# Two-layer modulated deformable convolution with group norm, batch norm and residuals

A Trainium2 kernel in raw Bass, and a series of changes to it. Each change is traced through the code, then its result is given.

The kernel runs a sequence of phases, each an engine block with its own buffers and semaphores: constants, input statistics, group norm, weight splitting, output scaling, a prepare phase, coordinates, sampling, then, in the layer without running statistics, batch norm and residual. In `phase_prepare` each block of `RB` rows is loaded into `raw`, normalised into `xn`, split into fp16 halves `xh` and `xl`, transposed through PSUM into `stage` for the corner table, and convolved for the offsets. In `phase_sample` each step gathers four corners per pixel into one of three `G` slots, mixes them into `acc`, transposes them into `ps_t`, splits them into `sh_` and `sl_`, and accumulates one tap in `ps_o`. Most buffers exist twice, chosen by step parity. Semaphores count finished steps, many of them opened at 1 or more so that waits such as `n` or `n + 2` name a definite step.

## The inputs

The reference program's inputs, by name, type and shape:

~~~text
x: float32 [2, 256, 96, 96]
L0_conv_w_off: float32 [27, 256, 3, 3]
L0_conv_b_off: float32 [27]
L0_conv_w_dcn: float32 [256, 256, 3, 3]
L0_conv_b_dcn: float32 [256]
L0_conv_gamma: float32 [256]
L0_conv_beta: float32 [256]
L1_conv_w_off: float32 [27, 256, 3, 3]
L1_conv_b_off: float32 [27]
L1_conv_w_dcn: float32 [256, 256, 3, 3]
L1_conv_b_dcn: float32 [256]
L1_conv_gamma: float32 [256]
L1_conv_beta: float32 [256]
L1_conv_bn_mean: float32 [256]
L1_conv_bn_var: float32 [256]
~~~

## The kernel

This version passes the check below.

~~~python
import concourse.bass as bass
from concourse import mybir
from contextlib import ExitStack
F32 = mybir.dt.float32
F16 = mybir.dt.float16
I32 = mybir.dt.int32
U32 = mybir.dt.uint32
ALU = mybir.AluOpType
ACT = mybir.ActivationFunctionType
AX = mybir.AxisListType.X
P = 128
TAPS = 9
OFFS = 27
OPAD = 32
RB = 4
TILE = 128
MACRO = 4
MPX = TILE * MACRO
CORNERS = 4
SLOTS = 3
GN_EPS = 1e-5
BN_EPS = 1e-5
WRANGE = 64.0
GROUP = 8
class Shapes:
    def __init__(self, x):
        self.B, self.C, self.H, self.W = x.shape
        self.KC = self.C // P
        self.HW = self.H * self.W
        self.NB = self.H // RB
        self.BPX = RB * self.W
        self.BT = self.BPX // TILE
        self.NT = self.B * self.HW // TILE
        self.NM = self.NT // MACRO
        self.TH, self.TW = self.H + 1, self.W + 1
        self.CH = 1536 if self.HW % 3072 == 0 else 512
        self.NCH = self.HW // self.CH
        assert self.NB % 2 == 0 and self.NM % 2 == 0 and self.NCH % 2 == 0
        assert self.HW % MPX == 0 and self.BPX % TILE == 0 and self.W + 2 <= P
class Link:
    def __init__(self, eng, sem):
        self.eng, self.sem, self.at = eng, sem, 0
    def __call__(self, instruction):
        self.at += 1
        instruction.then_inc(self.sem, 1)
        self.eng.wait_ge(self.sem, self.at)
class Tools:
    def __init__(self, nc, sh, keep):
        self.nc, self.sh, self.keep = nc, sh, keep
    def sem(self, name):
        return self.keep.enter_context(self.nc.semaphore(name))
    def sb(self, name, shape, dt, stack=None):
        return (stack or self.keep).enter_context(self.nc.sbuf_tensor(name, shape, dt))
    def ps(self, name, shape, dt, stack):
        return stack.enter_context(self.nc.psum_tensor(name, shape, dt))
def newton_rsqrt(dve, link, v, root, out, tmp):
    link(dve.reciprocal(out, root))
    link(dve.tensor_tensor(tmp, out, out, ALU.mult))
    link(dve.tensor_tensor(tmp, tmp, v, ALU.mult))
    link(dve.tensor_scalar(tmp, tmp, -0.5, 1.5, ALU.mult, ALU.add))
    link(dve.tensor_tensor(out, out, tmp, ALU.mult))
def phase_constants(t, K, dram):
    nc, sh = t.nc, t.sh
    loaded, zero_ready, zeroed = t.sem("const_loaded"), t.sem("zero_ready"), t.sem("border_zeroed")
    rows = sh.TH
    with ExitStack() as st:
        zeros = t.sb("zeros", [P, 2 * sh.C], F32, st)
        block = st.enter_context(nc.Block())
        @block.vector
        def _(dve):
            dve.memset(zeros[:, :], 0.0).then_inc(zero_ready, 1)
        @block.sync
        def _(sp):
            n = 0
            for dst, src in ((K.ident, dram["ident"]), (K.gmat, dram["gmat"]), (K.fold, dram["fold"])):
                sp.dma_start(dst[:, :], src).then_inc(loaded, 16)
                n += 16
            sp.wait_ge(zero_ready, 1)
            z = 0
            for b in range(sh.B):
                tab = dram["table"][b * sh.TH * sh.TW:(b + 1) * sh.TH * sh.TW, :].rearrange(
                    "(y x) (s c) -> y x s c", x=sh.TW, c=sh.C)
                for slot, (dy, dx) in enumerate(((0, 0), (1, 0), (0, 1), (1, 1))):
                    sp.dma_start(tab[dy * sh.H, :, slot, :], zeros[0:sh.TW, 0:sh.C]).then_inc(zeroed, 16)
                    sp.dma_start(tab[1 - dy:1 - dy + sh.H, dx * sh.W, slot, :],
                                 zeros[0:sh.H, 0:sh.C]).then_inc(zeroed, 16)
                    z += 32
            sp.wait_ge(loaded, n)
            sp.wait_ge(zeroed, z)
    assert rows <= P
def phase_input_stats(t, K, x):
    nc, sh = t.nc, t.sh
    loaded = [t.sem(f"in_loaded{i}") for i in range(2)]
    used = t.sem("in_used")
    src = x.rearrange("b (k p) h w -> (b k) p (h w)", p=P)
    with ExitStack() as st:
        xin = [t.sb(f"stat_in{i}", [P, sh.CH], F32, st) for i in range(2)]
        block = st.enter_context(nc.Block())
        @block.sync
        def _(sp):
            with sp.Fori(0, sh.B * sh.KC) as bk:
                for c in range(sh.NCH):
                    sp.wait_ge(used, bk * sh.NCH + c)
                    sp.dma_start(xin[c % 2][:, :], src[bk, :, c * sh.CH:(c + 1) * sh.CH])\
                        .then_inc(loaded[c % 2], 16)
        @block.vector
        def _(dve):
            dve.sem_inc(used, 1)
            with dve.Fori(0, sh.B * sh.KC) as bk:
                for c in range(sh.NCH):
                    dve.wait_ge(loaded[c % 2], bk * (8 * sh.NCH) + 16 * (c // 2 + 1))
                    for j in range(sh.CH // 512):
                        i = dve.bn_stats(K.xstats[:, bk, c * (sh.CH // 512) + j, :],
                                         xin[c % 2][:, j * 512:(j + 1) * 512])
                    i.then_inc(used, 1)
def phase_group_norm(t, K, tag):
    nc, sh = t.nc, t.sh
    n = sh.B * sh.KC
    dve_step = t.sem(f"gn_step{tag}")
    mean_ready, mean_summed = t.sem(f"gn_mean_ready{tag}"), t.sem(f"gn_mean_summed{tag}")
    var_ready, var_summed = t.sem(f"gn_var_ready{tag}"), t.sem(f"gn_var_summed{tag}")
    root_asked, root_done = t.sem(f"gn_root_asked{tag}"), t.sem(f"gn_root_done{tag}")
    with ExitStack() as st:
        mv = t.sb(f"gn_mv{tag}", [P, n, 2], F32, st)
        mean = t.sb(f"gn_mean{tag}", [P, n], F32, st)
        dev = t.sb(f"gn_dev{tag}", [P, n], F32, st)
        gmean = t.sb(f"gn_gmean{tag}", [P, n], F32, st)
        var = t.sb(f"gn_var{tag}", [P, n], F32, st)
        root = t.sb(f"gn_root{tag}", [P, n], F32, st)
        tmp = t.sb(f"gn_tmp{tag}", [P, n], F32, st)
        ps_mean = t.ps(f"gn_ps_mean{tag}", [P, 512], F32, st)
        ps_var = t.ps(f"gn_ps_var{tag}", [P, 512], F32, st)
        block = st.enter_context(nc.Block())
        @block.vector
        def _(dve):
            link = Link(dve, dve_step)
            for i in range(n):
                link(dve.bn_aggr(mv[:, i, :], K.xstats[:, i, :, :].rearrange("p a b -> p (a b)")))
            dve.tensor_copy(mean[:, :], mv[:, :, 0]).then_inc(mean_ready, 1)
            dve.wait_ge(mean_summed, 1)
            link(dve.tensor_copy(gmean[:, :], ps_mean[:, 0:n]))
            link(dve.tensor_tensor(dev[:, :], mean[:, :], gmean[:, :], ALU.subtract))
            link(dve.tensor_tensor(dev[:, :], dev[:, :], dev[:, :], ALU.mult))
            dve.tensor_tensor(dev[:, :], dev[:, :], mv[:, :, 1], ALU.add).then_inc(var_ready, 1)
            dve.wait_ge(var_summed, 1)
            dve.tensor_scalar(var[:, :], ps_var[:, 0:n], GN_EPS, None, ALU.add).then_inc(root_asked, 1)
            dve.wait_ge(root_done, 1)
            newton_rsqrt(dve, link, var[:, :], root[:, :], K.gscale[:, :], tmp[:, :])
            link(dve.tensor_tensor(tmp[:, :], gmean[:, :], K.gscale[:, :], ALU.mult))
            dve.tensor_scalar(K.gshift[:, :], tmp[:, :], -1.0, None, ALU.mult)
        @block.tensor
        def _(pe):
            pe.wait_ge(mean_ready, 1)
            pe.matmul(ps_mean[:, 0:n], K.gmat[:, :], mean[:, :], start=True, stop=True).then_inc(mean_summed, 1)
            pe.wait_ge(var_ready, 1)
            pe.matmul(ps_var[:, 0:n], K.gmat[:, :], dev[:, :], start=True, stop=True).then_inc(var_summed, 1)
        @block.scalar
        def _(act):
            act.wait_ge(root_asked, 1)
            act.activation(root[:, :], var[:, :], ACT.Sqrt).then_inc(root_done, 1)
def phase_weights(t, K, w, tag):
    nc, sh = t.nc, t.sh
    nd, no = sh.KC * TAPS * sh.C, sh.KC * TAPS * OFFS
    wd_loaded, wo_loaded, small_loaded = (t.sem(f"{n}_loaded{tag}") for n in ("wd", "wo", "small"))
    dve_step = t.sem(f"w_step{tag}")
    max_ready, max_done = t.sem(f"w_max_ready{tag}"), t.sem(f"w_max_done{tag}")
    with ExitStack() as st:
        wd = t.sb(f"wd_raw{tag}", [P, nd], F32, st)
        wo = t.sb(f"wo_raw{tag}", [P, no], F32, st)
        amax = t.sb(f"w_amax{tag}", [P, 2], F32, st)
        gmax = t.sb(f"w_gmax{tag}", [P, 2], F32, st)
        inv = t.sb(f"w_inv{tag}", [P, 2], F32, st)
        block = st.enter_context(nc.Block())
        wo3 = wo[:, :].rearrange("p (a o) -> p a o", o=OFFS)
        @block.sync
        def _(sp):
            sp.dma_start(wd[:, :].rearrange("p (k n) -> p k n", k=sh.KC),
                         w["w_dcn"].rearrange("(k p) t o -> p k (t o)", p=P)).then_inc(wd_loaded, 16)
            sp.dma_start(wo[:, :].rearrange("p (k n) -> p k n", k=sh.KC),
                         w["w_off"].rearrange("(k p) t o -> p k (t o)", p=P)).then_inc(wo_loaded, 16)
            for j in range(sh.BT):
                sp.dma_start(K.boff[:, j, :], w["b_off"].rearrange("(a n) -> a n", a=1)
                             .to_broadcast([P, OFFS])).then_inc(small_loaded, 16)
            for i, name in enumerate(K.vec_names):
                sp.dma_start(K.vecs[:, i, :], w[name]).then_inc(small_loaded, 16)
            sp.wait_ge(small_loaded, 16 * (sh.BT + len(K.vec_names)))
        @block.vector
        def _(dve):
            link = Link(dve, dve_step)
            link(dve.memset(K.woh[:, :, :], 0.0))
            link(dve.memset(K.wol[:, :, :], 0.0))
            dve.wait_ge(wo_loaded, 16)
            dve.tensor_reduce(amax[:, 1:2], wo[:, :], AX, ALU.max, apply_absolute_value=True).then_inc(max_ready, 1)
            dve.wait_ge(wd_loaded, 16)
            dve.tensor_reduce(amax[:, 0:1], wd[:, :], AX, ALU.max, apply_absolute_value=True).then_inc(max_ready, 1)
            dve.wait_ge(max_done, 1)
            link(dve.tensor_scalar(K.unscale[:, :], gmax[:, :], 1e-30, 1.0 / WRANGE, ALU.max, ALU.mult))
            link(dve.reciprocal(inv[:, :], K.unscale[:, :]))
            link(dve.tensor_scalar(K.woh[:, :, 0:OFFS], wo3, inv[:, 1:2], None, ALU.mult))
            dve.scalar_tensor_tensor(K.wol[:, :, 0:OFFS], wo3, inv[:, 1:2], K.woh[:, :, 0:OFFS],
                                     ALU.mult, ALU.subtract)
            link(dve.tensor_scalar(K.wdh[:, :], wd[:, :], inv[:, 0:1], None, ALU.mult))
            dve.scalar_tensor_tensor(K.wdl[:, :], wd[:, :], inv[:, 0:1], K.wdh[:, :], ALU.mult, ALU.subtract)
        @block.gpsimd
        def _(pool):
            pool.wait_ge(max_ready, 2)
            pool.partition_all_reduce(gmax[:, :], amax[:, :], P, bass.bass_isa.ReduceOp.max).then_inc(max_done, 1)
def phase_prepare(t, K, x, table, tag):
    nc, sh = t.nc, t.sh
    NB, W, KC = sh.NB, sh.W, sh.KC
    HR = RB + 2
    raw_loaded = [t.sem(f"raw_loaded{i}{tag}") for i in range(2)]
    normed = t.sem(f"normed{tag}")
    high_done = t.sem(f"high_done{tag}")
    low_done = t.sem(f"low_done{tag}")
    turned = t.sem(f"turned{tag}")
    staged = t.sem(f"staged{tag}")
    written = [t.sem(f"tab_written{i}{tag}") for i in range(2)]
    conv_done = t.sem(f"off_conv{tag}")
    om_copied = t.sem(f"om_copied{tag}")
    om_turned = t.sem(f"om_turned{tag}")
    om_done = t.sem(f"om_done{tag}")
    pads = t.sem(f"pads{tag}")
    xsrc = x.rearrange("b (k p) h w -> b p k (h w)", p=P)
    tab = table.rearrange("(b y x) (s c) -> b y x s c", y=sh.TH, x=sh.TW, c=sh.C)
    with ExitStack() as st:
        raw = [t.sb(f"raw{i}{tag}", [P, KC, HR, W], F32, st) for i in range(2)]
        xn = [t.sb(f"xn{i}{tag}", [P, KC, HR, W], F32, st) for i in range(2)]
        xh = [t.sb(f"xh{i}{tag}", [P, KC, HR, W + 2], F16, st) for i in range(2)]
        xl = [t.sb(f"xl{i}{tag}", [P, KC, HR, W + 2], F16, st) for i in range(2)]
        stage = [t.sb(f"stage{i}{tag}", [W, RB, sh.C], F32, st) for i in range(2)]
        om_sb = [t.sb(f"om_sb{i}{tag}", [P, sh.BPX], F32, st) for i in range(2)]
        ps_x = [t.ps(f"ps_x{i}{tag}", [P, RB * sh.C], F32, st) for i in range(2)]
        ps_om = [t.ps(f"ps_om{i}{tag}", [P, 512], F32, st) for i in range(2)]
        ps_ot = [t.ps(f"ps_ot{i}{tag}", [P, 512], F32, st) for i in range(2)]
        block = st.enter_context(nc.Block())
        def blocks(eng, body):
            with eng.Fori(0, sh.B) as b:
                body(b * NB, b, 0, 0, 1, HR, True, False)
                with eng.Fori(0, NB // 2 - 1) as q:
                    for e in (1, 2):
                        body(b * NB + q * 2 + e, b, q * 2 + e, e % 2, 0, HR, False, False)
                body(b * NB + (NB - 1), b, NB - 1, 1, 0, HR - 1, False, True)
        @block.gpsimd
        def _(pool):
            def load(n, b, r, par, lo, hi, top, bottom):
                pool.wait_ge(normed, n)
                pool.dma_start(raw[par][:, :, lo:hi, :].rearrange("p k r w -> p k (r w)"),
                               xsrc[b, :, :, bass.ds(r * (RB * W) + (lo - 1) * W, (hi - lo) * W)])\
                    .then_inc(raw_loaded[par], 16)
            blocks(pool, load)
        @block.scalar
        def _(act):
            act.sem_inc(normed, 1)
            act.sem_inc(om_copied, 1)
            def copy_offsets(n, par):
                act.wait_ge(conv_done, n + 2)
                act.wait_ge(om_turned, n)
                act.activation(om_sb[par][:, :], ps_om[par][:, 0:sh.BPX], ACT.Copy).then_inc(om_copied, 1)
            def norm(n, b, r, par, lo, hi, top, bottom):
                act.wait_ge(raw_loaded[par], n * 8 + (16 - 8 * par))
                act.wait_ge(turned, n)
                act.wait_ge(low_done, n)
                act.nop(nofuse=True)
                for k in range(KC):
                    i = act.activation(xn[par][:, k, lo:hi, :], raw[par][:, k, lo:hi, :], ACT.Identity,
                                       bias=K.gshift[:, bass.ds(b * KC + k, 1)],
                                       scale=K.gscale[:, bass.ds(b * KC + k, 1)])
                i.then_inc(normed, 1)
                act.wait_ge(normed, n + 2)
                act.wait_ge(conv_done, n)
                for k in range(KC):
                    i = act.activation(xh[par][:, k, lo:hi, 1:W + 1], xn[par][:, k, lo:hi, :], ACT.Copy)
                i.then_inc(high_done, 1)
                if not top:
                    copy_offsets(n - 1, 1 - par)
                if bottom:
                    copy_offsets(n, par)
            blocks(act, norm)
        @block.vector
        def _(dve):
            dve.sem_inc(low_done, 1)
            dve.sem_inc(staged, 1)
            dve.sem_inc(om_done, 1)
            for par in range(2):
                for buf in (xh[par], xl[par]):
                    dve.memset(buf[:, :, :, 0:1], 0.0)
                    i = dve.memset(buf[:, :, :, W + 1:W + 2], 0.0)
            i.then_inc(pads, 1)
            dve.wait_ge(pads, 1)
            def store_offsets(n, b, r, par):
                dve.wait_ge(om_turned, n + 2)
                dve.scalar_tensor_tensor(
                    K.om[:, bass.ds(b * (sh.HW // TILE) + r * sh.BT, sh.BT), :],
                    ps_ot[par][:, 0:sh.BT * OPAD].rearrange("p (t o) -> p t o", o=OPAD)[:, :, 0:OFFS],
                    K.unscale[:, 1:2], K.boff[:, :, :], ALU.mult, ALU.add).then_inc(om_done, 1)
            def split_and_stage(n, b, r, par, lo, hi, top, bottom):
                dve.wait_ge(conv_done, n)
                if top:
                    dve.memset(xh[par][:, :, 0:1, :], 0.0)
                    dve.memset(xl[par][:, :, 0:1, :], 0.0)
                if bottom:
                    dve.memset(xh[par][:, :, HR - 1:HR, :], 0.0)
                    dve.memset(xl[par][:, :, HR - 1:HR, :], 0.0)
                dve.wait_ge(high_done, n + 1)
                for k in range(KC):
                    i = dve.tensor_tensor(xl[par][:, k, lo:hi, 1:W + 1], xn[par][:, k, lo:hi, :],
                                          xh[par][:, k, lo:hi, 1:W + 1], ALU.subtract)
                i.then_inc(low_done, 1)
                dve.wait_ge(turned, n + 2)
                dve.wait_ge(written[par], n * 32 - 32 * par)
                dve.tensor_copy(stage[par][:, :, :].rearrange("w r c -> w (r c)"), ps_x[par][0:W, :])\
                    .then_inc(staged, 1)
                if not top:
                    store_offsets(n - 1, b, r - 1, 1 - par)
                if bottom:
                    store_offsets(n, b, r, par)
            blocks(dve, split_and_stage)
        terms = [(k, tap) for k in range(KC) for tap in range(TAPS)]
        @block.tensor
        def _(pe):
            pe.sem_inc(turned, 1)
            pe.sem_inc(conv_done, 1)
            pe.sem_inc(om_turned, 1)
            pe.wait_ge(pads, 1)
            def turn_offsets(n, par):
                pe.wait_ge(om_copied, n + 2)
                pe.wait_ge(om_done, n)
                for j in range(sh.BT):
                    i = pe.matmul(ps_ot[par][:, j * OPAD:(j + 1) * OPAD], om_sb[par][:, j * TILE:(j + 1) * TILE],
                                  K.fold[:, :], start=True, stop=True)
                i.then_inc(om_turned, 1)
            def turn_and_convolve(n, b, r, par, lo, hi, top, bottom):
                pe.wait_ge(normed, n + 2)
                pe.wait_ge(staged, n)
                for row in range(RB):
                    for k in range(KC):
                        at = row * sh.C + k * P
                        i = pe.transpose(ps_x[par][0:W, at:at + P], xn[par][:, k, 1 + row, :], K.ident[:, :])
                i.then_inc(turned, 1)
                if not top:
                    turn_offsets(n - 1, 1 - par)
                pe.wait_ge(low_done, n + 2)
                pe.wait_ge(om_copied, n)
                for pas, (wt, xt) in enumerate(((K.woh, xh), (K.wol, xh), (K.woh, xl))):
                    for q, (k, tap) in enumerate(terms):
                        g = q % 4
                        ky, kx = tap // 3, tap % 3
                        i = pe.matmul(ps_om[par][g * OPAD:(g + 1) * OPAD, 0:sh.BPX],
                                      wt[:, k * TAPS + tap, :],
                                      xt[par][:, k, ky:ky + RB, kx:kx + W],
                                      start=(pas == 0 and q < 4), stop=(pas == 2 and q >= len(terms) - 4))
                i.then_inc(conv_done, 1)
                if bottom:
                    turn_offsets(n, par)
            blocks(pe, turn_and_convolve)
        @block.sync
        def _(sp):
            def write(n, b, r, par, lo, hi, top, bottom):
                sp.wait_ge(staged, n + 2)
                for slot, (dy, dx) in enumerate(((0, 0), (1, 0), (0, 1), (1, 1))):
                    sp.dma_start(tab[b, bass.ds(r * RB + (1 - dy), RB), 1 - dx:1 - dx + W, slot, :]
                                 .rearrange("r x c -> x r c"), stage[par][:, :, :]).then_inc(written[par], 16)
            blocks(sp, write)
            for par in range(2):
                sp.wait_ge(written[par], 32 * sh.B * NB)
def phase_coordinates(t, K, dram, tag):
    nc, sh = t.nc, t.sh
    base_loaded = t.sem(f"base_loaded{tag}")
    mask_done = t.sem(f"mask_done{tag}")
    dve_step = t.sem(f"co_step{tag}")
    with ExitStack() as st:
        def plane(name, dt=F32):
            return t.sb(name + tag, [P, sh.NT, TAPS], dt, st)[:, :, :]
        base = {c: plane(f"base_{c}") for c in "yx"}
        low = {c: plane(f"low_{c}") for c in "yx"}
        above = {c: plane(f"above_{c}") for c in "yx"}
        below = {c: plane(f"below_{c}") for c in "yx"}
        whole, mask = plane("whole", I32), plane("mask")
        block = st.enter_context(nc.Block())
        @block.sync
        def _(sp):
            for c in "yx":
                sp.dma_start(base[c].rearrange("p t k -> p (t k)"), dram["base_" + c]).then_inc(base_loaded, 16)
        @block.scalar
        def _(act):
            act.activation(mask, K.om[:, :, 18:27], ACT.Sigmoid).then_inc(mask_done, 1)
        @block.vector
        def _(dve):
            link = Link(dve, dve_step)
            dve.wait_ge(base_loaded, 32)
            for c, size, first in (("y", sh.H, 0), ("x", sh.W, 1)):
                link(dve.tensor_tensor(above[c], K.om[:, :, first:18:2], base[c], ALU.add))
                link(dve.tensor_scalar(above[c], above[c], -1.0, float(size), ALU.max, ALU.min))
                link(dve.tensor_copy(whole, above[c]))
                link(dve.tensor_copy(low[c], whole))
                link(dve.tensor_tensor(below[c], low[c], above[c], ALU.is_gt))
                link(dve.tensor_tensor(low[c], low[c], below[c], ALU.subtract))
                link(dve.tensor_scalar(low[c], low[c], float(size - 1), None, ALU.min))
                link(dve.tensor_tensor(above[c], above[c], low[c], ALU.subtract))
                link(dve.tensor_scalar(below[c], above[c], -1.0, 1.0, ALU.mult, ALU.add))
            dve.wait_ge(mask_done, 1)
            link(dve.tensor_tensor(below["y"], below["y"], mask, ALU.mult))
            link(dve.tensor_tensor(above["y"], above["y"], mask, ALU.mult))
            for corner, (wy, wx) in enumerate(((below, below), (above, below), (below, above), (above, above))):
                dve.tensor_tensor(K.wts[:, :, :, corner], wy["y"], wx["x"], ALU.mult)
            link(dve.scalar_tensor_tensor(low["y"], low["y"], float(sh.TW), low["x"], ALU.mult, ALU.add))
            per = sh.NT // sh.B
            for b in range(sh.B):
                dve.tensor_scalar(K.idx[:, b * per:(b + 1) * per, :], low["y"][:, b * per:(b + 1) * per, :],
                                  float(b * sh.TH * sh.TW + sh.TW + 1), None, ALU.add)
            dve.memset(K.idx[:, sh.NT:sh.NT + MACRO, :], 0)
def phase_sample(t, K, table, dst, residual, tag):
    nc, sh = t.nc, t.sh
    KC, C = sh.KC, sh.C
    SPI = 2 * TAPS
    gathered = [t.sem(f"gathered{i}{tag}") for i in range(SLOTS)]
    idx_ready = t.sem(f"idx_ready{tag}")
    corner0 = t.sem(f"corner0{tag}")
    mixed = t.sem(f"mixed{tag}")
    sampled = t.sem(f"sampled{tag}")
    turned = t.sem(f"s_turned{tag}")
    high_done = t.sem(f"s_high{tag}")
    low_done = t.sem(f"s_low{tag}")
    convolved = t.sem(f"convolved{tag}")
    evacuated = t.sem(f"evacuated{tag}")
    finished = t.sem(f"finished{tag}")
    stored = [t.sem(f"stored{i}{tag}") for i in range(2)]
    res_loaded = [t.sem(f"res_loaded{i}{tag}") for i in range(2)] if residual is not None else None
    MPI = sh.HW // MPX
    def by_pixel(a):
        return a.rearrange("b (k p) h w -> b p k (h w)", p=P)
    with ExitStack() as st:
        G = [t.sb(f"G{i}{tag}", [P, MACRO, CORNERS * C], F32, st) for i in range(SLOTS)]
        acc = [t.sb(f"acc{i}{tag}", [P, MACRO, C], F32, st) for i in range(2)]
        sh_ = [t.sb(f"samp_h{i}{tag}", [P, KC, MPX], F16, st) for i in range(2)]
        sl_ = [t.sb(f"samp_l{i}{tag}", [P, KC, MPX], F16, st) for i in range(2)]
        outs = [t.sb(f"outs{i}{tag}", [P, KC, MPX], F32, st) for i in range(2)]
        idxs = [t.sb(f"idxs{i}{tag}", [P, MACRO, TAPS], U32, st) for i in range(2)]
        res = [t.sb(f"res{i}{tag}", [P, KC, MPX], F32, st) for i in range(2)] if residual is not None else None
        ps_t = [t.ps(f"ps_t{i}{tag}", [P, KC, MPX], F32, st) for i in range(2)]
        ps_o = [t.ps(f"ps_o{i}{tag}", [P, KC, MPX], F32, st) for i in range(2)]
        block = st.enter_context(nc.Block())
        @block.gpsimd
        def _(pool):
            with pool.Fori(0, sh.NM // 2) as it:
                for s in range(SPI):
                    n, mp, tap, slot = it * SPI + s, s // TAPS, s % TAPS, s % SLOTS
                    if tap == 0:
                        pool.wait_ge(idx_ready, it * 2 + (mp + 1))
                    pool.wait_ge(sampled, n * MACRO)
                    pool.nop(nofuse=True)
                    for j in range(MACRO):
                        pool.indirect_dma_start(
                            G[slot][:, j, :], None, table,
                            bass.IndirectOffsetOnAxis(idxs[mp][:, j, tap:tap + 1], 0))\
                            .then_inc(gathered[slot], 16)
        def weight(it, s, j, corner):
            tile = it * (2 * MACRO) + (s // TAPS * MACRO + j)
            return K.wts[:, bass.ds(tile, 1), s % TAPS, corner]
        @block.scalar
        def _(act):
            act.sem_inc(evacuated, 1)
            def high(it, s):
                n, par = it * SPI + s, s % 2
                act.wait_ge(turned, n + 2)
                act.wait_ge(convolved, n)
                act.activation(sh_[par][:, :, :], ps_t[par][:, :, :], ACT.Copy).then_inc(high_done, 1)
            def evacuate(it, mp):
                m = it * 2 + mp
                act.wait_ge(convolved, it * SPI + (mp + 1) * TAPS + 1)
                act.wait_ge(finished, m)
                act.wait_ge(stored[mp], it * 16)
                for k in range(KC):
                    if residual is None:
                        i = act.activation(outs[mp][:, k, :], ps_o[mp][:, k, :], ACT.Identity,
                                           bias=K.oshift[:, k:k + 1], scale=K.oscale[:, k:k + 1])
                    else:
                        i = act.activation(outs[mp][:, k, :], ps_o[mp][:, k, :], ACT.Relu,
                                           bias=K.oshift[:, k:k + 1], scale=K.oscale[:, k:k + 1])
                i.then_inc(evacuated, 1)
            with act.Fori(0, sh.NM // 2) as it:
                for s in range(SPI):
                    n, slot, par = it * SPI + s, s % SLOTS, s % 2
                    act.wait_ge(gathered[slot], it * (16 * MACRO * SPI // SLOTS) + 16 * MACRO * (s // SLOTS + 1))
                    act.wait_ge(turned, n)
                    act.nop(nofuse=True)
                    for j in range(MACRO):
                        act.activation(acc[par][:, j, :], G[slot][:, j, 0:C], ACT.Copy,
                                       scale=weight(it, s, j, 0)).then_inc(corner0, 1)
                    if s:
                        high(it, s - 1)
                    if s == TAPS + 1:
                        evacuate(it, 0)
                high(it, SPI - 1)
                evacuate(it, 1)
        @block.vector
        def _(dve):
            dve.sem_inc(sampled, (SLOTS - 1) * MACRO)
            dve.sem_inc(low_done, 1)
            dve.sem_inc(finished, 1)
            def stage_rows(tile, mp):
                dve.tensor_copy(idxs[mp][:, :, :], K.idx[:, tile, :]).then_inc(idx_ready, 1)
            def low(it, s):
                n, par = it * SPI + s, s % 2
                dve.wait_ge(high_done, n + 1)
                dve.tensor_tensor(sl_[par][:, :, :], ps_t[par][:, :, :], sh_[par][:, :, :], ALU.subtract)\
                    .then_inc(low_done, 1)
            def finish(it, mp):
                m = it * 2 + mp
                dve.wait_ge(evacuated, m + 2)
                if residual is None:
                    for k in range(KC):
                        i = dve.bn_stats(K.ystats[:, k, m, :], outs[mp][:, k, :])
                else:
                    dve.wait_ge(res_loaded[mp], it * 16 + 16)
                    i = dve.tensor_tensor(outs[mp][:, :, :], outs[mp][:, :, :], res[mp][:, :, :], ALU.add)
                i.then_inc(finished, 1)
            stage_rows(slice(0, MACRO), 0)
            with dve.Fori(0, sh.NM // 2) as it:
                for s in range(SPI):
                    n, slot, par = it * SPI + s, s % SLOTS, s % 2
                    if s % TAPS == 0:
                        dve.wait_ge(sampled, n * MACRO + (SLOTS - 1) * MACRO)
                        stage_rows(bass.ds(it * (2 * MACRO) + (s // TAPS + 1) * MACRO, MACRO),
                                   (s // TAPS + 1) % 2)
                    for corner in range(1, CORNERS):
                        for j in range(MACRO):
                            if corner == 1:
                                dve.wait_ge(corner0, n * MACRO + j + 1)
                            else:
                                dve.wait_ge(mixed, n * (2 * MACRO) + (corner - 2) * MACRO + j + 1)
                            dve.scalar_tensor_tensor(
                                acc[par][:, j, :], G[slot][:, j, corner * C:(corner + 1) * C],
                                weight(it, s, j, corner), acc[par][:, j, :], ALU.mult, ALU.add)\
                                .then_inc(sampled if corner == CORNERS - 1 else mixed, 1)
                        if corner == 1 and s:
                            low(it, s - 1)
                    if s == TAPS + 1:
                        finish(it, 0)
                low(it, SPI - 1)
                finish(it, 1)
        @block.tensor
        def _(pe):
            pe.sem_inc(turned, 1)
            pe.sem_inc(convolved, 1)
            def turn(it, s):
                n, par = it * SPI + s, s % 2
                pe.wait_ge(sampled, n * MACRO + SLOTS * MACRO)
                pe.wait_ge(low_done, n)
                for j in range(MACRO):
                    for k in range(KC):
                        i = pe.transpose(ps_t[par][:, k, j * TILE:(j + 1) * TILE],
                                         acc[par][:, j, k * P:(k + 1) * P], K.ident[:, :])
                i.then_inc(turned, 1)
            def convolve(it, s):
                n, par, mp, tap = it * SPI + s, s % 2, s // TAPS, s % TAPS
                pe.wait_ge(low_done, n + 2)
                if tap == 0:
                    pe.wait_ge(evacuated, it * 2 + mp)
                for o in range(KC):
                    for k in range(KC):
                        at = (k * TAPS + tap) * C + o * P
                        for pas, (wt, xt) in enumerate(((K.wdh, sh_), (K.wdh, sl_), (K.wdl, sh_))):
                            i = pe.matmul(ps_o[mp][:, o, :], wt[:, at:at + P], xt[par][:, k, :],
                                          start=(tap == 0 and k == 0 and pas == 0),
                                          stop=(tap == TAPS - 1 and k == KC - 1 and pas == 2))
                i.then_inc(convolved, 1)
            with pe.Fori(0, sh.NM // 2) as it:
                for s in range(SPI):
                    if s:
                        convolve(it, s - 1)
                    turn(it, s)
                convolve(it, SPI - 1)
        @block.sync
        def _(sp):
            with sp.Fori(0, sh.B) as b:
                with sp.Fori(0, MPI // 2) as q:
                    for mp in range(2) if residual is not None else ():
                        sp.wait_ge(finished, b * MPI + q * 2 + mp)
                        sp.dma_start(res[mp][:, :, :],
                                     by_pixel(residual)[b, :, :, bass.ds(q * (2 * MPX) + mp * MPX, MPX)])\
                            .then_inc(res_loaded[mp], 16)
                    for mp in range(2):
                        sp.wait_ge(evacuated if residual is None else finished, b * MPI + q * 2 + (mp + 2))
                        sp.dma_start(by_pixel(dst)[b, :, :, bass.ds(q * (2 * MPX) + mp * MPX, MPX)],
                                     outs[mp][:, :, :]).then_inc(stored[mp], 16)
            for mp in range(2):
                sp.wait_ge(stored[mp], 16 * (sh.NM // 2))
def phase_out_scale(t, K, running, tag):
    nc, sh = t.nc, t.sh
    v = {name: K.vecs[:, i, :] for i, name in enumerate(K.vec_names)}
    un = K.unscale[:, 0:1]
    dve_step = t.sem(f"os_step{tag}")
    root_asked, root_done = t.sem(f"os_root_asked{tag}"), t.sem(f"os_root_done{tag}")
    with ExitStack() as st:
        tmp = t.sb(f"os_tmp{tag}", [P, sh.KC], F32, st)
        inv = t.sb(f"os_inv{tag}", [P, sh.KC], F32, st)
        var = t.sb(f"os_var{tag}", [P, sh.KC], F32, st)
        root = t.sb(f"os_root{tag}", [P, sh.KC], F32, st)
        block = st.enter_context(nc.Block())
        @block.vector
        def _(dve):
            link = Link(dve, dve_step)
            if not running:
                link(dve.memset(tmp[:, :], 1.0))
                dve.tensor_scalar(K.oscale[:, :], tmp[:, :], un, None, ALU.mult)
                dve.tensor_copy(K.oshift[:, :], v["b_dcn"])
                return
            dve.tensor_scalar(var[:, :], v["bn_var"], BN_EPS, None, ALU.add).then_inc(root_asked, 1)
            dve.wait_ge(root_done, 1)
            newton_rsqrt(dve, link, var[:, :], root[:, :], inv[:, :], tmp[:, :])
            link(dve.tensor_tensor(inv[:, :], inv[:, :], v["gamma"], ALU.mult))
            dve.tensor_scalar(K.oscale[:, :], inv[:, :], un, None, ALU.mult)
            link(dve.tensor_tensor(tmp[:, :], v["b_dcn"], v["bn_mean"], ALU.subtract))
            link(dve.tensor_tensor(tmp[:, :], tmp[:, :], inv[:, :], ALU.mult))
            dve.tensor_tensor(K.oshift[:, :], tmp[:, :], v["beta"], ALU.add)
        @block.scalar
        def _(act):
            if running:
                act.wait_ge(root_asked, 1)
                act.activation(root[:, :], var[:, :], ACT.Sqrt).then_inc(root_done, 1)
def phase_batch_norm(t, K, tag):
    nc, sh = t.nc, t.sh
    v = {name: K.vecs[:, i, :] for i, name in enumerate(K.vec_names)}
    dve_step = t.sem(f"bn_step{tag}")
    root_asked, root_done = t.sem(f"bn_root_asked{tag}"), t.sem(f"bn_root_done{tag}")
    with ExitStack() as st:
        mv = t.sb(f"bn_mv{tag}", [P, sh.KC, 2], F32, st)
        var = t.sb(f"bn_var{tag}", [P, sh.KC], F32, st)
        root = t.sb(f"bn_root{tag}", [P, sh.KC], F32, st)
        tmp = t.sb(f"bn_tmp{tag}", [P, sh.KC], F32, st)
        block = st.enter_context(nc.Block())
        @block.vector
        def _(dve):
            link = Link(dve, dve_step)
            for k in range(sh.KC):
                link(dve.bn_aggr(mv[:, k, :], K.ystats[:, k, :, :].rearrange("p a b -> p (a b)")))
            dve.tensor_scalar(var[:, :], mv[:, :, 1], BN_EPS, None, ALU.add).then_inc(root_asked, 1)
            dve.wait_ge(root_done, 1)
            newton_rsqrt(dve, link, var[:, :], root[:, :], K.bscale[:, :], tmp[:, :])
            link(dve.tensor_tensor(K.bscale[:, :], K.bscale[:, :], v["gamma"], ALU.mult))
            link(dve.tensor_tensor(tmp[:, :], mv[:, :, 0], K.bscale[:, :], ALU.mult))
            dve.tensor_tensor(K.bshift[:, :], v["beta"], tmp[:, :], ALU.subtract)
        @block.scalar
        def _(act):
            act.wait_ge(root_asked, 1)
            act.activation(root[:, :], var[:, :], ACT.Sqrt).then_inc(root_done, 1)
def phase_residual(t, K, x, y, dst, tag):
    nc, sh = t.nc, t.sh
    loaded = [t.sem(f"r_loaded{i}{tag}") for i in range(2)]
    relued = t.sem(f"r_relued{tag}")
    done = t.sem(f"r_done{tag}")
    stored = [t.sem(f"r_stored{i}{tag}") for i in range(2)]
    view = {n: a.rearrange("b (k p) h w -> b k p (h w)", p=P) for n, a in (("x", x), ("y", y), ("d", dst))}
    per = sh.KC * sh.NCH
    with ExitStack() as st:
        xb = [t.sb(f"r_x{i}{tag}", [P, sh.CH], F32, st) for i in range(2)]
        yb = [t.sb(f"r_y{i}{tag}", [P, sh.CH], F32, st) for i in range(2)]
        ob = [t.sb(f"r_o{i}{tag}", [P, sh.CH], F32, st) for i in range(2)]
        block = st.enter_context(nc.Block())
        @block.sync
        def _(sp):
            with sp.Fori(0, sh.B) as b:
                for k in range(sh.KC):
                    for c in range(sh.NCH):
                        i, px = c % 2, slice(c * sh.CH, (c + 1) * sh.CH)
                        sp.wait_ge(done, b * per + k * sh.NCH + c)
                        sp.dma_start(yb[i][:, :], view["y"][b, k, :, px]).then_inc(loaded[i], 16)
                        sp.dma_start(xb[i][:, :], view["x"][b, k, :, px]).then_inc(loaded[i], 16)
        @block.scalar
        def _(act):
            with act.Fori(0, sh.B) as b:
                for k in range(sh.KC):
                    for c in range(sh.NCH):
                        i = c % 2
                        act.wait_ge(loaded[i], b * (per * 16) + (k * sh.NCH + c - i) * 16 + 32)
                        act.activation(yb[i][:, :], yb[i][:, :], ACT.Relu, bias=K.bshift[:, k:k + 1],
                                       scale=K.bscale[:, k:k + 1]).then_inc(relued, 1)
        @block.vector
        def _(dve):
            dve.sem_inc(done, 1)
            with dve.Fori(0, sh.B) as b:
                for k in range(sh.KC):
                    for c in range(sh.NCH):
                        i, n = c % 2, b * per + k * sh.NCH + c
                        dve.wait_ge(relued, n + 1)
                        dve.wait_ge(stored[i], b * (per * 8) + (k * sh.NCH + c - i) * 8)
                        dve.tensor_tensor(ob[i][:, :], yb[i][:, :], xb[i][:, :], ALU.add).then_inc(done, 1)
                        dve.wait_ge(done, n + 2)
                        for j in range(sh.CH // 512):
                            q = dve.bn_stats(K.xstats[:, bass.ds(b * sh.KC + k, 1), c * (sh.CH // 512) + j, :],
                                             ob[i][:, j * 512:(j + 1) * 512])
                        q.then_inc(K.counted, 1)
        @block.gpsimd
        def _(pool):
            with pool.Fori(0, sh.B) as b:
                for k in range(sh.KC):
                    for c in range(sh.NCH):
                        i, n, px = c % 2, b * per + k * sh.NCH + c, slice(c * sh.CH, (c + 1) * sh.CH)
                        pool.wait_ge(K.counted, n + 1)
                        pool.dma_start(view["d"][b, k, :, px], ob[i][:, :]).then_inc(stored[i], 16)
            for i in range(2):
                pool.wait_ge(stored[i], 8 * sh.B * per)
class Kept:
    pass
def deformable_net(nc, x, layers, consts, out):
    sh = Shapes(x)
    KC, C = sh.KC, sh.C
    with ExitStack() as keep:
        t = Tools(nc, sh, keep)
        K = Kept()
        K.ident = t.sb("ident", [P, P], F32)
        K.gmat = t.sb("gmat", [P, P], F32)
        K.fold = t.sb("fold", [P, OPAD], F32)
        K.xstats = t.sb("xstats", [P, sh.B * KC, sh.HW // 512, 6], F32)
        K.ystats = t.sb("ystats", [P, KC, sh.NM, 6], F32)
        K.gscale = t.sb("gscale", [P, sh.B * KC], F32)
        K.gshift = t.sb("gshift", [P, sh.B * KC], F32)
        K.oscale = t.sb("oscale", [P, KC], F32)
        K.oshift = t.sb("oshift", [P, KC], F32)
        K.bscale = t.sb("bscale", [P, KC], F32)
        K.bshift = t.sb("bshift", [P, KC], F32)
        K.unscale = t.sb("unscale", [P, 2], F32)
        K.vecs = t.sb("vecs", [P, 5, KC], F32)
        K.boff = t.sb("boff", [P, sh.BT, OFFS], F32)
        K.wdh = t.sb("wdh", [P, KC * TAPS * C], F16)
        K.wdl = t.sb("wdl", [P, KC * TAPS * C], F16)
        K.woh = t.sb("woh", [P, KC * TAPS, OPAD], F16)
        K.wol = t.sb("wol", [P, KC * TAPS, OPAD], F16)
        K.om = t.sb("om", [P, sh.NT, OFFS], F32)
        K.wts = t.sb("wts", [P, sh.NT, TAPS, CORNERS], F32)
        K.idx = t.sb("idx", [P, sh.NT + MACRO, TAPS], U32)
        K.counted = t.sem("counted")
        table = nc.dram_tensor("table", [sh.B * sh.TH * sh.TW, CORNERS * C], F32).ap()
        y = nc.dram_tensor("conv_out", [sh.B, C, sh.H, sh.W], F32).ap()
        x1 = nc.dram_tensor("layer_out", [sh.B, C, sh.H, sh.W], F32).ap()
        dram = dict(consts, table=table)
        phase_constants(t, K, dram)
        phase_input_stats(t, K, x)
        for layer, w in enumerate(layers):
            tag = f"_{layer}"
            src = x if layer == 0 else x1
            running = "bn_var" in w
            K.vec_names = [n for n in ("b_dcn", "gamma", "beta", "bn_mean", "bn_var") if n in w]
            phase_group_norm(t, K, tag)
            phase_weights(t, K, w, tag)
            phase_out_scale(t, K, running, tag)
            phase_prepare(t, K, src, table, tag)
            phase_coordinates(t, K, dram, tag)
            if running:
                phase_sample(t, K, table, out, src, tag)
            else:
                phase_sample(t, K, table, y, None, tag)
                phase_batch_norm(t, K, tag)
                phase_residual(t, K, src, y, x1, tag)
def kernel(**inputs):
    import numpy as np
    import concourse.bacc as bacc
    from concourse.bass_utils import run_bass_kernel_spmd
    x = np.ascontiguousarray(inputs["x"])
    B, C, H, W = x.shape
    arrays = {"x": x}
    for layer in range(2):
        pre = f"L{layer}_conv_"
        for name in ("w_off", "b_off", "w_dcn", "b_dcn", "gamma", "beta") + (("bn_mean", "bn_var") if layer else ()):
            a = np.asarray(inputs[pre + name])
            if name.startswith("w_"):
                a = a.reshape(a.shape[0], C, TAPS).transpose(1, 2, 0)
            elif name != "b_off":
                a = a.reshape(C // P, P).T
            arrays[f"l{layer}_{name}"] = np.ascontiguousarray(a)
    NT = B * H * W // TILE
    lane, tile, tap = np.arange(P)[:, None, None], np.arange(NT)[None, :, None], np.arange(TAPS)[None, None, :]
    pixel = (tile * TILE + lane) % (H * W)
    arrays["base_y"] = (pixel // W - 1 + tap // 3).astype(np.float32).reshape(P, NT * TAPS)
    arrays["base_x"] = (pixel % W - 1 + tap % 3).astype(np.float32).reshape(P, NT * TAPS)
    chan = np.arange(P)
    arrays["ident"] = np.eye(P, dtype=np.float32)
    arrays["gmat"] = ((chan[:, None] // GROUP == chan[None, :] // GROUP) / np.float32(GROUP)).astype(np.float32)
    arrays["fold"] = (chan[:, None] % OPAD == np.arange(OPAD)[None, :]).astype(np.float32)
    nc = bacc.Bacc("TRN2", target_bir_lowering=False, num_devices=1)
    aps = {name: nc.dram_tensor(f"in_{name}", a.shape, mybir.dt.from_np(a.dtype), kind="ExternalInput").ap()
           for name, a in arrays.items()}
    out = nc.dram_tensor("out", x.shape, F32, kind="ExternalOutput").ap()
    layers = [{name[3:]: ap for name, ap in aps.items() if name.startswith(f"l{layer}_")} for layer in range(2)]
    consts = {name: aps[name] for name in ("base_y", "base_x", "ident", "gmat", "fold")}
    deformable_net(nc, aps["x"], layers, consts, out)
    r = run_bass_kernel_spmd(nc, [{f"in_{name}": a for name, a in arrays.items()}], core_ids=[0])
    return r.results[0]["out"]
~~~

## The check

Each version is built for the chip and then run in the instruction-level simulator with its race detector on. The run must end, and the outputs must be finite and agree with the reference within bounds. A version can fail by a data race (a PSUM bank conflict among them), a semaphore race, a deadlock, NaN or inf, wrong values, a read of memory that it has not written, or a refusal by the build. The simulator fills memory that was never written with NaN and refuses most reads of bytes that still belong to an earlier tile.

## Change 1, to the kernel above

~~~diff
--- before.py
+++ after.py
@@ -261,7 +261,6 @@
                 act.wait_ge(raw_loaded[par], n * 8 + (16 - 8 * par))
                 act.wait_ge(turned, n)
                 act.wait_ge(low_done, n)
-                act.nop(nofuse=True)
                 for k in range(KC):
                     i = act.activation(xn[par][:, k, lo:hi, :], raw[par][:, k, lo:hi, :], ACT.Identity,
                                        bias=K.gshift[:, bass.ds(b * KC + k, 1)],
@@ -449,7 +448,6 @@
                     if tap == 0:
                         pool.wait_ge(idx_ready, it * 2 + (mp + 1))
                     pool.wait_ge(sampled, n * MACRO)
-                    pool.nop(nofuse=True)
                     for j in range(MACRO):
                         pool.indirect_dma_start(
                             G[slot][:, j, :], None, table,
@@ -484,7 +482,6 @@
                     n, slot, par = it * SPI + s, s % SLOTS, s % 2
                     act.wait_ge(gathered[slot], it * (16 * MACRO * SPI // SLOTS) + 16 * MACRO * (s // SLOTS + 1))
                     act.wait_ge(turned, n)
-                    act.nop(nofuse=True)
                     for j in range(MACRO):
                         act.activation(acc[par][:, j, :], G[slot][:, j, 0:C], ACT.Copy,
                                        scale=weight(it, s, j, 0)).then_inc(corner0, 1)
~~~

The change removes the three `nop(nofuse=True)` instructions that stood between the semaphore waits and the work in `norm`, in the gather loop and in the corner-0 loop. Two things are to be checked: whether every gather into `G[slot]` still starts only after `sampled` reaches `n * MACRO`, and whether every activation writing `xn[par]` or `acc[par]` still starts only after all waits printed before it.

`sampled` opens at `(SLOTS - 1) * MACRO` = 8 and gains 4 per step, one per `j` of corner 3. `pool.wait_ge(sampled, n * MACRO)` needs n - 2 finished steps, 0 to n - 3, and step n - 3 is the previous user of `G[slot]`, since slots repeat every 3 steps. That wait stands directly ahead of the four `indirect_dma_start` calls. The Trainium skill, page "DMA: Bandwidth & Descriptors", says a semaphore wait is served on the issuing sequencer before dispatch, so none of the four leaves early.

In `norm`, `turned` and `low_done` open at 1, so waits for n cover blocks 0 to n - 2, the earlier readers of `xn[par]`; `raw_loaded[par]` covers block n's load. For `acc[par]`, `turned` at n covers the transposes of step n - 2, and `gathered[slot]` counts 64 per step. These waits precede the activations in the scalar stream, and the Trainium skill, page "PSUM — Partial Sum Buffer", states that the ScalarE queue is strict FIFO. The removed nops moved no data and raised no semaphore, so both places hold.

Verdict: it passes the check.

Result: the version passed the check.

## Change 2, to the kernel above

~~~diff
--- before.py
+++ after.py
@@ -53,6 +53,9 @@
         return (stack or self.keep).enter_context(self.nc.sbuf_tensor(name, shape, dt))
     def ps(self, name, shape, dt, stack):
         return stack.enter_context(self.nc.psum_tensor(name, shape, dt))
+def open_count(t, K, eng, sem):
+    i, K.opened = K.opened, K.opened + 1
+    eng.dma_start(K.opening[0:1, i * P:(i + 1) * P], K.dram["ident"][0:1, :]).then_inc(sem, 16)
 def newton_rsqrt(dve, link, v, root, out, tmp):
     link(dve.reciprocal(out, root))
     link(dve.tensor_tensor(tmp, out, out, ALU.mult))
@@ -100,12 +103,12 @@
         def _(sp):
             with sp.Fori(0, sh.B * sh.KC) as bk:
                 for c in range(sh.NCH):
-                    sp.wait_ge(used, bk * sh.NCH + c)
+                    sp.wait_ge(used, bk * sh.NCH + (c + 1))
                     sp.dma_start(xin[c % 2][:, :], src[bk, :, c * sh.CH:(c + 1) * sh.CH])\
                         .then_inc(loaded[c % 2], 16)
         @block.vector
         def _(dve):
-            dve.sem_inc(used, 1)
+            dve.sem_inc(used, 2)
             with dve.Fori(0, sh.B * sh.KC) as bk:
                 for c in range(sh.NCH):
                     dve.wait_ge(loaded[c % 2], bk * (8 * sh.NCH) + 16 * (c // 2 + 1))
@@ -244,7 +247,7 @@
         @block.gpsimd
         def _(pool):
             def load(n, b, r, par, lo, hi, top, bottom):
-                pool.wait_ge(normed, n)
+                pool.wait_ge(normed, n + 1)
                 pool.dma_start(raw[par][:, :, lo:hi, :].rearrange("p k r w -> p k (r w)"),
                                xsrc[b, :, :, bass.ds(r * (RB * W) + (lo - 1) * W, (hi - lo) * W)])\
                     .then_inc(raw_loaded[par], 16)
~~~

The change raises the opening count of `used` and its wait by one, makes `load` wait for `normed` at `n + 1`, and defines a helper `open_count`. Two things are to be checked: whether `normed` can reach `n + 1` without the load that waits for it, and whether `used` still keeps each load from overwriting an `xin` buffer that `bn_stats` has yet to read.

`act.sem_inc(normed, 1)` opens `normed` at 1, and `norm` adds 1 per block on its last `xn` activation. Load 0 asks for 1 and leaves at once. Load n asks for n normalised blocks, 0 to n - 1. Block n - 1 waits for its own load on `raw_loaded[par]` and for `turned` and `low_done` at n - 1; both open at 1, so they draw on blocks 0 to n - 3. Every supplier of load n is an earlier block, so no circle forms. `raw[par]` was last read by block n - 2, which the count covers with one block to spare.

`used` opens at 2 and gains 1 on the last `bn_stats` of each chunk. Chunk m, with m = `bk * sh.NCH + c`, waits for m + 1, so m - 1 chunks are read, 0 to m - 2. Chunk m - 2 is the previous occupant of `xin[c % 2]`, because `NCH` is even. Chunks 0 and 1 ask for 1 and 2, which the opening supplies. `def open_count` binds a name and issues no instruction by itself. Both orders hold.

Verdict: it passes the check.

Result: the version passed the check.

## Change 3, on top of change 1

~~~diff
--- before.py
+++ after.py
@@ -286,7 +286,6 @@
                     dve.memset(buf[:, :, :, 0:1], 0.0)
                     i = dve.memset(buf[:, :, :, W + 1:W + 2], 0.0)
             i.then_inc(pads, 1)
-            dve.wait_ge(pads, 1)
             def store_offsets(n, b, r, par):
                 dve.wait_ge(om_turned, n + 2)
                 dve.scalar_tensor_tensor(
@@ -482,6 +481,7 @@
                     n, slot, par = it * SPI + s, s % SLOTS, s % 2
                     act.wait_ge(gathered[slot], it * (16 * MACRO * SPI // SLOTS) + 16 * MACRO * (s // SLOTS + 1))
                     act.wait_ge(turned, n)
+                    act.nop(nofuse=True)
                     for j in range(MACRO):
                         act.activation(acc[par][:, j, :], G[slot][:, j, 0:C], ACT.Copy,
                                        scale=weight(it, s, j, 0)).then_inc(corner0, 1)
~~~

The change deletes the vector engine's own wait on `pads` in `phase_prepare` and puts `act.nop(nofuse=True)` back before the corner-0 activations in `phase_sample`. Two things are to be checked: whether the `top` memsets of row 0 in `xh[par]` and `xl[par]` are ordered after the pad-column memsets they overlap, and whether the corner-0 activations stay behind the waits on `gathered[slot]` and `turned`.

The loops over `par` and `buf` issue eight memsets that zero columns 0 and `W + 1` of every row; only the eighth carries `then_inc(pads, 1)`. The vector queue goes on to `split_and_stage` with n = 0, `par` = 0 and `top` true, where `dve.memset(xh[par][:, :, 0:1, :], 0.0)` covers row 0 over all W + 2 columns and so rewrites the pad bytes of `xh[0]`. Between them stands `dve.wait_ge(conv_done, n)`, whose target 0 is met from the start. `pe.wait_ge(pads, 1)` holds the tensor engine only. The Trainium skill, page "VectorE: DVE Perf Modes", states that the flush between vector operations is not a data-visibility fence, so queue order does not complete the first write.

The corner-0 activations follow the waits on `gathered[slot]` and `turned` in the scalar stream, and the nop between them touches no buffer; that place holds.

Two writes to the same bytes of `xh[0]` thus have no semaphore between them, a data race; `xl[0]` repeats it one line later. Both store 0.0, so a chip's bytes would be unharmed, but the race detector requires the order.

Verdict: it fails with a data race.

Result: the version failed with a data race.

~~~text
RaceCondition: Single-core race (core 0)
WRITE(xh0_0) without proper synchronization with prior op WRITE(xh0_0) which is DVE instruction #104, but this WRITE is only synchronized with DVE instructions through #103.
Prior Instruction I-636 : DVE Memset out=[dt.float16@xh0_0_set:[[1176, 128], [98, 12]]] mode=Const constant=0 
Current Instruction I-652 : DVE Memset wait:S[off_conv_0]>=R[DVE_tmp_649] out=[dt.uint32@xh0_0_set:[[588, 128], [294, 2], [1, 49]]] mode=Const constant=0 
~~~

## Change 4, on top of change 1

~~~diff
--- before.py
+++ after.py
@@ -261,6 +261,7 @@
                 act.wait_ge(raw_loaded[par], n * 8 + (16 - 8 * par))
                 act.wait_ge(turned, n)
                 act.wait_ge(low_done, n)
+                act.nop()
                 for k in range(KC):
                     i = act.activation(xn[par][:, k, lo:hi, :], raw[par][:, k, lo:hi, :], ACT.Identity,
                                        bias=K.gshift[:, bass.ds(b * KC + k, 1)],
@@ -286,7 +287,6 @@
                     dve.memset(buf[:, :, :, 0:1], 0.0)
                     i = dve.memset(buf[:, :, :, W + 1:W + 2], 0.0)
             i.then_inc(pads, 1)
-            dve.wait_ge(pads, 1)
             def store_offsets(n, b, r, par):
                 dve.wait_ge(om_turned, n + 2)
                 dve.scalar_tensor_tensor(
@@ -448,6 +448,7 @@
                     if tap == 0:
                         pool.wait_ge(idx_ready, it * 2 + (mp + 1))
                     pool.wait_ge(sampled, n * MACRO)
+                    pool.nop()
                     for j in range(MACRO):
                         pool.indirect_dma_start(
                             G[slot][:, j, :], None, table,
@@ -482,6 +483,7 @@
                     n, slot, par = it * SPI + s, s % SLOTS, s % 2
                     act.wait_ge(gathered[slot], it * (16 * MACRO * SPI // SLOTS) + 16 * MACRO * (s // SLOTS + 1))
                     act.wait_ge(turned, n)
+                    act.nop()
                     for j in range(MACRO):
                         act.activation(acc[par][:, j, :], G[slot][:, j, 0:C], ACT.Copy,
                                        scale=weight(it, s, j, 0)).then_inc(corner0, 1)
~~~

The change adds a plain `nop()` after the waits in `norm`, the gather loop and the corner-0 loop, and deletes the vector engine's wait on `pads`. Two things are to be checked: whether the `top` memsets of `xh[par]` and `xl[par]` are ordered after the pad-column memsets they overlap, and whether the gathers into `G[slot]` stay behind the wait on `sampled`.

Row 0 of `xh[0]` has two writers on the vector engine. The first pair of the eight pad memsets writes columns 0 and `W + 1` of all its rows. Then block 0, called with `par` = 0 and `top` true, runs `dve.memset(xh[par][:, :, 0:1, :], 0.0)` over all W + 2 columns of row 0. `i.then_inc(pads, 1)` still signals the pad memsets, but the vector engine now meets only `dve.wait_ge(conv_done, n)` before block 0's memset, and with n = 0 that is satisfied by a count of zero. The engine starts the two memsets in order, yet start order is not completion, so the overlapping writes to `xh[0]` are unsynchronised: a data race. `xl[0]` has the same overlap on the following line.

`sampled` opens at 8 and gains 4 per step, so `pool.wait_ge(sampled, n * MACRO)` covers steps 0 to n - 3, the previous user of `G[slot]` included. The wait precedes the `nop()` and all four gathers in the gpsimd stream; that place holds.

Both memsets store 0.0, so a chip would leave the same bytes. The race detector still refuses the unordered pair.

Verdict: it fails with a data race.

Result: the version failed with a data race.

~~~text
RaceCondition: Single-core race (core 0)
WRITE(xh0_0) without proper synchronization with prior op WRITE(xh0_0) which is DVE instruction #104, but this WRITE is only synchronized with DVE instructions through #103.
Prior Instruction I-640 : DVE Memset out=[dt.float16@xh0_0_set:[[1176, 128], [98, 12]]] mode=Const constant=0 
Current Instruction I-656 : DVE Memset wait:S[off_conv_0]>=R[DVE_tmp_653] out=[dt.uint32@xh0_0_set:[[588, 128], [294, 2], [1, 49]]] mode=Const constant=0 
~~~

## Change 5, to the kernel above

~~~diff
--- before.py
+++ after.py
@@ -251,24 +251,24 @@
             blocks(pool, load)
         @block.scalar
         def _(act):
-            act.sem_inc(normed, 1)
-            act.sem_inc(om_copied, 1)
+            act.sem_inc(normed, 2)
+            act.sem_inc(om_copied, 2)
             def copy_offsets(n, par):
-                act.wait_ge(conv_done, n + 2)
-                act.wait_ge(om_turned, n)
+                act.wait_ge(conv_done, n + 3)
+                act.wait_ge(om_turned, n + 1)
                 act.activation(om_sb[par][:, :], ps_om[par][:, 0:sh.BPX], ACT.Copy).then_inc(om_copied, 1)
             def norm(n, b, r, par, lo, hi, top, bottom):
                 act.wait_ge(raw_loaded[par], n * 8 + (16 - 8 * par))
-                act.wait_ge(turned, n)
-                act.wait_ge(low_done, n)
+                act.wait_ge(turned, n + 1)
+                act.wait_ge(low_done, n + 1)
                 act.nop(nofuse=True)
                 for k in range(KC):
                     i = act.activation(xn[par][:, k, lo:hi, :], raw[par][:, k, lo:hi, :], ACT.Identity,
                                        bias=K.gshift[:, bass.ds(b * KC + k, 1)],
                                        scale=K.gscale[:, bass.ds(b * KC + k, 1)])
                 i.then_inc(normed, 1)
-                act.wait_ge(normed, n + 2)
-                act.wait_ge(conv_done, n)
+                act.wait_ge(normed, n + 3)
+                act.wait_ge(conv_done, n + 1)
                 for k in range(KC):
                     i = act.activation(xh[par][:, k, lo:hi, 1:W + 1], xn[par][:, k, lo:hi, :], ACT.Copy)
                 i.then_inc(high_done, 1)
@@ -279,9 +279,9 @@
             blocks(act, norm)
         @block.vector
         def _(dve):
-            dve.sem_inc(low_done, 1)
-            dve.sem_inc(staged, 1)
-            dve.sem_inc(om_done, 1)
+            dve.sem_inc(low_done, 2)
+            dve.sem_inc(staged, 2)
+            dve.sem_inc(om_done, 2)
             for par in range(2):
                 for buf in (xh[par], xl[par]):
                     dve.memset(buf[:, :, :, 0:1], 0.0)
~~~

The change opens `normed`, `om_copied`, `low_done`, `staged` and `om_done` at two in `phase_prepare` and raises most of the scalar engine's waits by one. Two things are to be checked: whether the tensor engine's wait on `normed` at `n + 2` still places its transposes after block n's write of `xn[par]`, and whether `conv_done` can reach the `n + 3` that `copy_offsets` awaits.

`normed` opens at 2, so `pe.wait_ge(normed, n + 2)` asks for n finished blocks, 0 to n - 1. At n = 0 the opening alone meets it, and the transposes of block 0 may read `xn[0]` before `norm` writes it: a fault. `conv_done` still opens at 1 and gains 1 per block, ending at B * NB + 1. The last `copy_offsets` has n = B * NB - 1 and asks for B * NB + 2, a wait that is never met: a second fault, at the end of the phase.

An earlier one lies on the sync engine. `staged` opens at 2, and `sp.wait_ge(staged, n + 2)` asks for 2 at block 0, so the table write leaves and reads `stage[0]`. The writer of `stage[0]` is the vector engine's `tensor_copy`, which stands behind `high_done` at 1 and `turned` at 2, hence behind a load, activations and transposes. `dve.sem_inc(staged, 2)` precedes the eight pad memsets, while the tensor engine is held by `pe.wait_ge(pads, 1)` until the eighth. The sync engine is therefore released first, and it reads `stage[0]` unwritten.

Verdict: it reads memory that it has not written, or goes out of bounds.

Result: the version read memory that it had not written, or went out of bounds.

~~~text
RuntimeError: Attempt to read data for sbuf tensor stage0_0 (id: 54) accessed memory that's uninitialized
~~~

## Change 6, to the kernel above

~~~diff
--- before.py
+++ after.py
@@ -496,9 +496,9 @@
                 evacuate(it, 1)
         @block.vector
         def _(dve):
-            dve.sem_inc(sampled, (SLOTS - 1) * MACRO)
-            dve.sem_inc(low_done, 1)
-            dve.sem_inc(finished, 1)
+            dve.sem_inc(sampled, SLOTS * MACRO)
+            dve.sem_inc(low_done, 2)
+            dve.sem_inc(finished, 2)
             def stage_rows(tile, mp):
                 dve.tensor_copy(idxs[mp][:, :, :], K.idx[:, tile, :]).then_inc(idx_ready, 1)
             def low(it, s):
@@ -508,7 +508,7 @@
                     .then_inc(low_done, 1)
             def finish(it, mp):
                 m = it * 2 + mp
-                dve.wait_ge(evacuated, m + 2)
+                dve.wait_ge(evacuated, m + 3)
                 if residual is None:
                     for k in range(KC):
                         i = dve.bn_stats(K.ystats[:, k, m, :], outs[mp][:, k, :])
@@ -521,7 +521,7 @@
                 for s in range(SPI):
                     n, slot, par = it * SPI + s, s % SLOTS, s % 2
                     if s % TAPS == 0:
-                        dve.wait_ge(sampled, n * MACRO + (SLOTS - 1) * MACRO)
+                        dve.wait_ge(sampled, (n + SLOTS) * MACRO)
                         stage_rows(bass.ds(it * (2 * MACRO) + (s // TAPS + 1) * MACRO, MACRO),
                                    (s // TAPS + 1) % 2)
                     for corner in range(1, CORNERS):
@@ -542,12 +542,12 @@
                 finish(it, 1)
         @block.tensor
         def _(pe):
-            pe.sem_inc(turned, 1)
-            pe.sem_inc(convolved, 1)
+            pe.sem_inc(turned, 2)
+            pe.sem_inc(convolved, 2)
             def turn(it, s):
                 n, par = it * SPI + s, s % 2
-                pe.wait_ge(sampled, n * MACRO + SLOTS * MACRO)
-                pe.wait_ge(low_done, n)
+                pe.wait_ge(sampled, (n + 1 + SLOTS) * MACRO)
+                pe.wait_ge(low_done, n + 1)
                 for j in range(MACRO):
                     for k in range(KC):
                         i = pe.transpose(ps_t[par][:, k, j * TILE:(j + 1) * TILE],
~~~

The change raises the opening counts of `sampled`, `low_done`, `finished`, `turned` and `convolved` in `phase_sample`, and raises some waits in `finish`, the row staging and `turn`. Two things are to be checked: whether `evacuated` can reach `m + 3` when `finish` waits for it, and whether `high`'s wait on `turned` at `n + 2` still means step n's transposes into `ps_t[par]` are complete.

`evacuated` opens at 1, so `finish` needs m + 2 evacuations. For m = 0 the second is `evacuate(it, 1)`, behind step 17 of the scalar loop. The vector engine stands in `finish(it, 0)` after step 10 with `sampled` at 12 + 11 * 4 = 56, while gather 15 asks for 60, so the scalar engine never gets step 15's data and the circle closes. `turned` opens at 2, so `high` at `n + 2` asks for steps 0 to n - 1 only; step n's transposes into `ps_t[par]` are not covered. Both places are faults.

An earlier one is in `convolve`. `low_done` opens at 2, and `pe.wait_ge(low_done, n + 2)` asks for 2 at n = 0. In the tensor stream `convolve(it, 0)` directly follows `turn(it, 0)`, which needs step 0 alone: `sampled` at 16 = 12 + 4. Its first matmul pairs `K.wdh` with `sh_[0]`. The writer, `high(it, 0)`, stands in the scalar stream behind the wait on `gathered[1]` for step 1's four gathers and four more activations. The matmul reads `sh_[0]` unwritten, ten steps ahead of the deadlock.

Verdict: it reads memory that it has not written, or goes out of bounds.

Result: the version read memory that it had not written, or went out of bounds.

~~~text
RuntimeError: Attempt to read data for sbuf tensor samp_h0_0 (id: 73) accessed memory that's uninitialized
~~~
